# A change to a kernel

A Trainium2 kernel in raw Bass. Each change is traced through the code before it is run; then its result is given, and at the end why.

## The inputs

From the reference program:

~~~python
kernel_name = 'mk_adj_resnorm_d2_adj_r2_f76ee5'
~~~

The reference program's inputs, by name, type and shape:

~~~text
x: float32 [16, 512, 128]
adj: float32 [16, 512, 512]
nodemask: float32 [16, 512]
L0_gnn_weight: float32 [5, 128, 128]
L0_gnn_w_ih: float32 [384, 128]
L0_gnn_w_hh: float32 [384, 128]
L0_gnn_b_ih: float32 [384]
L0_gnn_b_hh: float32 [384]
L1_gnn_W1: float32 [5, 128, 256]
L1_gnn_b1: float32 [5, 256]
L1_gnn_W2: float32 [5, 256, 128]
L1_gnn_b2: float32 [5, 128]
L1_gnn_fusion_w: float32 [5]
~~~

## The kernel

This version passes the check below.

~~~python
from contextlib import ExitStack
import concourse.bass as bass
from concourse import mybir
ALU = mybir.AluOpType
ACT = mybir.ActivationFunctionType
AX_X = mybir.AxisListType.X
F32 = mybir.dt.float32
F16 = mybir.dt.float16
U32 = mybir.dt.uint32
P = 128
B, N, D = 16, 512, 128
L = 5
NI = N // P
K = B * L
LAST = K - B
GROUPS = [list(range(25)), [0, 1, 2, 3, 4, 5, 6, 7, 8], [0, 9, 10, 11, 12, 13, 14],
          [6, 7, 8, 12, 13, 14], [3, 4, 5, 9, 10, 11]]
G = len(GROUPS)
HID = 256
NH = HID // P
Q = 4
S = P // Q
NC = B // Q
EPS = 1e-5
WSCALE = 1024.0
UNSCALE = 1.0 / WSCALE
MIDDLE = (14, 62)
SEGMENTS = [0, (1, 13), 13, MIDDLE, 62, 63, 64, 65, 66, 67, 68, 69, 70, (71, 79), 79]
PARTS = [(0, 2), (2, 4)]
JOBS = G * len(PARTS)
PE_END = [("turn", 1), ("step", 80), ("turn", 2), ("step", 81)] + [
    ("turn", t) for t in range(3, JOBS + 3)]
ACT_END = [("turn", 1), ("step", 80), ("turn", 2), ("turn", 3), ("turn", 4), ("step", 81), ("step", 82)] + [
    ("turn", t) for t in range(5, JOBS + 2)]
DVE_END = [("step", 80), ("step", 81), ("turn", 3), ("step", 82), ("turn", 4), ("step", 83), ("turn", 5),
           ("turn", 6), ("normalise", 78), ("turn", 7), ("normalise", 79), ("turn", 8), ("stats", 0),
           ("turn", 9), ("out", 0)] + [
    ("turn", t) for t in range(10, JOBS + 4)] + [("stats", 1), ("out", 1)]
def walk(eng, iteration, before=None):
    for seg in SEGMENTS:
        if isinstance(seg, int):
            if before and seg in before:
                before[seg]()
            iteration(seg, seg)
        else:
            with eng.Fori(seg[0], seg[1] - 3, 4) as k0:
                for j in range(4):
                    iteration(k0 + j, seg[0] + j)
def finish(order, iteration, **parts):
    for what, n in order:
        if what == "step":
            iteration(n, n)
        else:
            parts[what](n)
def job_of(j):
    return (j % G, *PARTS[j // G])
def members_of(g, flat):
    rows = S if max(GROUPS[g]) >= S // 2 else S // 2
    return flat.rearrange("p (x n) -> p x n", n=S)[:, :, 0:rows]
def graph_of(k):
    return k % B if isinstance(k, int) else (k & (B - 1))
def layer_of(k):
    return k // B if isinstance(k, int) else (k >> 4)
def half(k):
    return k // 2 if isinstance(k, int) else (k >> 1)
def quarter(k):
    return k // 4 if isinstance(k, int) else (k >> 2)
def runs_of(members):
    runs = []
    for m in members:
        if runs and runs[-1][-1] == m - 1:
            runs[-1].append(m)
        else:
            runs.append([m])
    return runs
def one(i):
    return slice(i, i + 1) if isinstance(i, int) else bass.ds(i, 1)
def graph_net_kernel(nc, x, adj, nodemask, weight, w_ih, w_hh, b_ih, b_hh, W1, b1, W2, b2, fusion_w, out):
    ctx = ExitStack()
    with ctx:
        def sb(name, shape, dt):
            return ctx.enter_context(nc.sbuf_tensor(name, shape, dt))
        def pb(name, shape):
            return ctx.enter_context(nc.psum_tensor(name, shape, F32))
        def sem(name):
            return ctx.enter_context(nc.semaphore(name))
        A16 = sb("A16", [P, B, NI, N], F16)
        HT = sb("HT", [P, B, 2, N], F16)
        H = sb("H", [P, B, N], F32)
        AS = sb("AS", [P, 2, NI, N], F32)
        XS = sb("XS", [P, 4, NI, D], F32)
        NAT = sb("NAT", [P, 2, 2, NI, D], F16)
        AG = sb("AG", [P, 2, 2, N], F16)
        HF = sb("HF", [P, 2, N], F32)
        Y = sb("Y", [P, 4, NI, D], F32)
        R = sb("R", [P, N], F32)
        Z = sb("Z", [P, N], F32)
        T = sb("T", [P, N], F32)
        NN = sb("NN", [P, N], F32)
        E = sb("E", [P, N], F32)
        WC = sb("WC", [P, L, 2, 3, D], F16)
        WH = sb("WH", [P, 2, 3, D], F16)
        BRZ = sb("BRZ", [P, 2], F32)
        BHN = sb("BHN", [P, 1], F32)
        IDF = sb("IDF", [P, P], F32)
        I32 = sb("I32", [P, S], F32)
        rows_m, rows_i, rows_h, rows_1 = 0, B * NI, B * NI + 3, B * NI + 6
        ROWS = sb("ROWS", [rows_1 + G * NH, P], F32)
        COLS = sb("COLS", [P, rows_1 + G * NH], F32)
        MASK = COLS[:, 0:rows_i].rearrange("p (b i) -> p b i", b=B)
        BI = COLS[:, rows_i:rows_h]
        BH = COLS[:, rows_h:rows_1]
        B1 = COLS[:, rows_1:].rearrange("p (g j) -> p g j", g=G)
        ST = sb("ST", [P, NI, 6], F32)
        MV = sb("MV", [P, 4 + len(PARTS), NI, 2], F32)
        VE = sb("VE", [P, 4 + len(PARTS), NI + 1], F32)
        RS = sb("RS", [P, 4 + len(PARTS), NI + 1], F32)
        NB = sb("NB", [P, 4, NI], F32)
        NHALF = sb("NHALF", [P, G * NC], F32)
        BD = sb("BD", [P, G, NC, Q, S], F32)
        X1 = sb("X1", [P, NC, D], F32)
        CM = sb("CM", [P, G, S], F32)
        CMT = sb("CMT", [P, G, S], F32)
        FW = sb("FW", [P, G], F32)
        FS = sb("FS", [P, 4], F32)
        MS = sb("MS", [P, G], F32)
        DEG = sb("DEG", [P, 3, G * NC], F32)
        DG = [DEG[:, i, :] for i in range(3)]
        scr = A16[:, B - 4:B, :, :].rearrange("p b i n -> p (b i n)").bitcast(F32)
        off = [0]
        def scratch(n):
            off[0] += n
            assert off[0] <= 4 * NI * N // 2
            return scr[:, off[0] - n:off[0]]
        WL = scratch(L * D).rearrange("p (l e) -> p l e", l=L)
        WLT = scratch(L * D).rearrange("p (l e) -> p l e", l=L)
        WI = scratch(3 * D).rearrange("p (g e) -> p g e", g=3)
        WHS = scratch(3 * D).rearrange("p (g e) -> p g e", g=3)
        WIT = scratch(3 * D)
        y_flat = Y[:, :, :, :].rearrange("p s i d -> p (s i d)")
        y_end = G * NC * S
        AM = y_flat[:, 0:y_end].rearrange("p (g c m) -> p g c m", g=G, c=NC)
        AT = y_flat[:, y_end:2 * y_end].rearrange("p (g c m) -> p g c m", g=G, c=NC)
        AB = y_flat[:, 2 * y_end:2 * y_end + NC * S].rearrange("p (c m) -> p c m", c=NC)
        AMF = y_flat[:, 0:y_end].rearrange("p (x m) -> p x m", m=S)
        as_flat = AS[:, :, :, :].rearrange("p s i n -> p (s i n)")
        W1S = as_flat[:, 0:G * HID].rearrange("p (g e) -> p g e", g=G)
        W2S = as_flat[:, G * HID:2 * G * HID].rearrange("p (g j e) -> p g j e", g=G, j=NH)
        B2S = as_flat[:, 2 * G * HID:2 * G * HID + G * D].rearrange("p (g e) -> p g e", g=G)
        w_end = 2 * G * HID + G * D
        YM = as_flat[:, w_end:w_end + NI * D].rearrange("p (i d) -> p i d", i=NI)
        lateA = A16[:, :, :, :].rearrange("p b i n -> p (b i n)").bitcast(F32)
        YT = lateA[:, 0:G * N].rearrange("p (g n) -> p g n", g=G)
        H1 = lateA[:, G * N:3 * G * N].rearrange("p (g j n) -> p g j n", g=G, j=NH)
        S2 = lateA[:, 3 * G * N:4 * G * N].rearrange("p (g c e) -> p g c e", g=G, c=NC)
        U = lateA[:, 4 * G * N:(4 * G + 2) * N].rearrange("p (s c e) -> p s c e", s=2, c=NC)
        FU = lateA[:, (4 * G + 2) * N:(4 * G + 3) * N].rearrange("p (c e) -> p c e", c=NC)
        ZO = lateA[:, (4 * G + 3) * N:(4 * G + 4) * N].rearrange("p (c e) -> p c e", c=NC)
        pAG = pb("pAG", [P, N])
        pR = pb("pR", [P, N])
        pZ = pb("pZ", [P, N])
        pIN = pb("pIN", [P, N])
        pHN = pb("pHN", [P, N])
        pF = pb("pF", [P, N])
        pA2 = pb("pA2", [P, 2, N])
        MERGE = (pR, pF, pHN)
        ld_x = [sem(f"ld_x{i}") for i in range(4)]
        ld_a = [sem(f"ld_a{i}") for i in range(2)]
        ld_w = sem("ld_w")
        ld_r = sem("ld_r")
        ld_c = sem("ld_c")
        ld_f = sem("ld_f")
        ld_g = sem("ld_g")
        st_y = [sem(f"st_y{i}") for i in range(4)]
        st_z = sem("st_z")
        ident = sem("ident")
        masks0 = sem("masks0")
        prep_t = sem("prep_t")
        prep_v = sem("prep_v")
        prep_a = sem("prep_a")
        wsplit_l = sem("wsplit_l")
        w_hi = sem("w_hi")
        cols_v = sem("cols_v")
        fw_max = sem("fw_max")
        chain = sem("chain")
        deg_v = sem("deg_v")
        BD_STEPS = 4 + Q
        bd_p = sem("bd_p")
        am_p = sem("am_p")
        nat_hi = sem("nat_hi")
        nat_lo = sem("nat_lo")
        a_cast = sem("a_cast")
        turn = [sem(f"turn{i}") for i in range(2)]
        hm = sem("hm")
        ag_mm = sem("ag_mm")
        ag_hi = sem("ag_hi")
        ag_lo = sem("ag_lo")
        r_mm = sem("r_mm")
        in_mm = sem("in_mm")
        z_mm = sem("z_mm")
        sig_r = sem("sig_r")
        sig_z = sem("sig_z")
        t_v = sem("t_v")
        u_v = sem("u_v")
        n_a = sem("n_a")
        d_v = sem("d_v")
        e_v = sem("e_v")
        h_v = sem("h_v")
        h_hi = sem("h_hi")
        h_lo = sem("h_lo")
        f_mm = sem("f_mm")
        f_ym = sem("f_ym")
        f_y = sem("f_y")
        f_st = sem("f_st")
        f_mv = sem("f_mv")
        f_var = sem("f_var")
        f_rs = sem("f_rs")
        f_nb = sem("f_nb")
        f_on = sem("f_on")
        c_a = sem("c_a")
        c_ae = sem("c_ae")
        c_b = sem("c_b")
        c_be = sem("c_be")
        c_s = sem("c_s")
        c_se = sem("c_se")
        c_d = sem("c_d")
        c_u = sem("c_u")
        c_m = sem("c_m")
        c_f = sem("c_f")
        z_v = sem("z_v")
        z_p = sem("z_p")
        z_o = sem("z_o")
        block = ctx.enter_context(nc.Block())
        @block.sync
        def _(sp):
            def load_x(slot, b):
                sp.dma_start(XS[:, slot, :, :],
                             x[one(b), :, :].rearrange("b (i p) d -> p (b i) d", p=P)).then_inc(ld_x[slot], 16)
            def load_a(slot, b):
                sp.dma_start(AS[:, slot, :, :],
                             adj[one(b), :, :].rearrange("b (i p) n -> p (b i) n", p=P)).then_inc(ld_a[slot], 16)
            sp.dma_start(WI, w_ih.rearrange("(g c) d -> c g d", c=P)).then_inc(ld_w, 16)
            sp.dma_start(WHS, w_hh.rearrange("(g c) d -> c g d", c=P)).then_inc(ld_w, 16)
            sp.dma_start(WL, weight.rearrange("l d e -> d l e")).then_inc(ld_w, 16)
            load_a(0, 0)
            for row, src in ((rows_m, nodemask.rearrange("b (i p) -> (b i) p", p=P)),
                             (rows_i, b_ih.rearrange("(g p) -> g p", p=P)),
                             (rows_h, b_hh.rearrange("(g p) -> g p", p=P)),
                             (rows_1, b1.rearrange("g (j p) -> (g j) p", p=P))):
                sp.dma_start(ROWS[row:row + src.shape[0], :], src).then_inc(ld_r, 16)
            load_x(2, 2)
            load_x(3, 3)
            load_a(1, 1)
            def transpose_x(b, s):
                sp.wait_ge(nat_lo, b + 1)
                sp.dma_start_transpose(HT[:, one(b), :, :].rearrange("p b h (i n) -> p (b h i) n", i=NI),
                                       NAT[:, s % 2, :, :, :].rearrange("p h i d -> p (h i d)"))\
                    .then_inc(turn[s % 2], 16)
            def transpose_h(k, s, b):
                sp.wait_ge(ag_mm, k - 1)
                sp.dma_start_transpose(NAT[:, s % 2, :, :, :].rearrange("p h i d -> p (h i) d"),
                                       HT[:, one(b), :, :].rearrange("p b h n -> p (b h n)"))\
                    .then_inc(turn[s % 2], 16)
            def next_a(k, s):
                sp.wait_ge(a_cast, k - 1)
                load_a(s % 2, k)
            def next_x(k, s):
                sp.wait_ge(nat_lo, k - 3)
                load_x(s % 4, k)
            def late_loads():
                for b in range(4):
                    sp.wait_ge(nat_lo, B - 3 + b)
                    load_x(b, b)
                for q in range(Q):
                    sp.dma_start(AB[S * q:S * q + S, :, :],
                                 adj.rearrange("(c q) n m -> q n c m", q=Q)[q, 0:S, :, 0:S]).then_inc(ld_c, 16)
                sp.wait_ge(a_cast, B)
                sp.dma_start(W1S, W1.rearrange("g d e -> d g e")).then_inc(ld_g, 16)
                sp.dma_start(W2S, W2.rearrange("g (j h) e -> h g j e", j=NH)).then_inc(ld_g, 16)
                sp.dma_start(B2S, b2.partition_broadcast(P)).then_inc(ld_g, 16)
            def store_y(b, slot):
                sp.wait_ge(f_on, b + 1)
                sp.dma_start(out[one(b), S:P, :].rearrange("b p d -> p (b d)"),
                             Y[S:P, slot, 0, :]).then_inc(st_y[slot], 16)
                sp.dma_start(out[one(b), P:N, :].rearrange("b (i p) d -> p (b i) d", p=P),
                             Y[:, slot, 1:NI, :]).then_inc(st_y[slot], 16)
            def next_x_again(f, slot):
                sp.wait_ge(f_y, f + 1)
                load_x(slot, f + 4)
            transpose_x(0, 0)
            transpose_x(1, 1)
            for b in range(2, 5):
                next_a(b, b)
            for b in range(4, 6):
                next_x(b, b)
            for b in range(2, 4):
                transpose_x(b, b)
                next_a(b + 3, b + 3)
                next_x(b + 4, b + 4)
            with sp.Fori(4, 9, 4) as b0:
                for j in range(4):
                    transpose_x(b0 + j, j)
                    next_a(b0 + j + 3, j + 3)
                    next_x(b0 + j + 4, j + 4)
            for b in range(12, B):
                transpose_x(b, b)
                if b + 3 < B:
                    next_a(b + 3, b + 3)
            for i in range(2):
                sp.wait_ge(turn[i], 16 * (B // 2))
            with sp.Fori(1, L - 1) as l:
                with sp.Fori(0, B - 3, 4) as b0:
                    for j in range(4):
                        transpose_h(l * B + b0 + j, j, b0 + j)
            late_loads()
            for b in range(8):
                transpose_h(LAST + b, b, b)
                if b >= 5:
                    next_x_again(b - 5, b - 5)
            with sp.Fori(8, B - 3, 4) as b0:
                for j in range(4):
                    transpose_h(b0 + LAST + j, j, b0 + j)
                    store_y(b0 - 8 + j, j)
                    next_x_again(b0 - 5 + j, (j + 3) % 4)
            next_x_again(B - 5, 3)
            for f in range(8, B):
                store_y(f, f % 4)
            for part, (c0, c1) in enumerate(PARTS):
                sp.wait_ge(z_o, part + 1)
                for q in range(Q):
                    sp.dma_start(out.rearrange("(c q) n d -> q n c d", q=Q)[q, 0:S, c0:c1],
                                 ZO[S * q:S * q + S, c0:c1, :]).then_inc(st_z, 16)
            for slot in range(4):
                sp.wait_ge(st_y[slot], 32 * (B // 4))
            sp.wait_ge(st_z, 16 * Q * len(PARTS))
        @block.gpsimd
        def _(pool):
            nc.gpsimd.memset(IDF[:, :], 0.0).then_inc(ident, 1)
            pool.wait_ge(ident, 1)
            nc.gpsimd.affine_select(out=IDF[:, :], in_=IDF[:, :], compare_op=ALU.not_equal, fill=1.0,
                                    base=0, pattern=[[-1, P]], channel_multiplier=1).then_inc(ident, 1)
            nc.gpsimd.memset(NHALF[:, :], -0.5)
            nc.gpsimd.memset(CM[:, :, :], 0.0).then_inc(masks0, 1)
            pool.wait_ge(masks0, 1)
            for g, members in enumerate(GROUPS):
                for run in runs_of(members):
                    last = nc.gpsimd.memset(CM[:, g, run[0]:run[-1] + 1], 1.0)
            last.then_inc(masks0, 1)
            def natural_lo(k, s):
                pool.wait_ge(nat_hi, k + 1)
                nc.gpsimd.tensor_tensor(NAT[:, s % 2, 1, :, :], XS[:, s % 4, :, :], NAT[:, s % 2, 0, :, :],
                                        ALU.subtract).then_inc(nat_lo, 1)
            def iteration(k, s):
                if LAST <= s - 1 < K - 1:
                    pool.wait_ge(n_a, k)
                    pool.wait_ge(h_v, k - 1)
                    nc.gpsimd.tensor_tensor(E[:, :], H[:, one(graph_of(k - 1)), :], NN[:, :],
                                            ALU.subtract).then_inc(d_v, 1)
                if s + 3 < B:
                    natural_lo(k + 3, s + 3)
                if s + 2 < B:
                    b = graph_of(k + 2)
                    pool.wait_ge(turn[s % 2], 16 * (half(k + 2) + 1))
                    nc.gpsimd.tensor_tensor(H[:, one(b), :], HT[:, one(b), 0, :], HT[:, one(b), 1, :],
                                            ALU.add).then_inc(hm, 1)
                if LAST <= s - 3 < K - 1:
                    f, slot = k - 3 - LAST, (s - 3) % 4
                    pool.wait_ge(f_ym, f + 1)
                    if s - 3 >= LAST + 4:
                        pool.wait_ge(st_y[slot], 32 * quarter(f))
                    pool.wait_ge(ld_x[slot], 16 * (B // 4) + 16 * (quarter(f) + 1))
                    nc.gpsimd.tensor_tensor(Y[:, slot, :, :], YM[:, :, :], XS[:, slot, :, :],
                                            ALU.add).then_inc(f_y, 1)
                if LAST <= s - 4 < K:
                    f, w = k - 4 - LAST, (s - 4) % 4
                    pool.wait_ge(f_var, f + 1)
                    nc.gpsimd.tensor_tensor(RS[:, w, :], VE[:, w, :], NHALF[:, 0:NI + 1], ALU.pow).then_inc(f_rs, 1)
            natural_lo(0, 0)
            natural_lo(1, 1)
            natural_lo(2, 2)
            for b in range(2):
                pool.wait_ge(turn[b], 16)
                nc.gpsimd.tensor_tensor(H[:, b, :], HT[:, b, 0, :], HT[:, b, 1, :], ALU.add).then_inc(hm, 1)
            def prepare_adjacency():
                g_ = nc.gpsimd
                n = [0]
                def link(ins):
                    n[0] += 1
                    ins.then_inc(bd_p, 1)
                    pool.wait_ge(bd_p, n[0])
                pool.wait_ge(ld_c, 16 * Q)
                for g in range(G):
                    last = g_.tensor_tensor(AM[:, g, :, :], AB[:, :, :],
                                            CM[:, g:g + 1, :].to_broadcast([P, NC, S]), ALU.mult)
                link(last)
                link(g_.tensor_tensor(AMF, AMF, I32[:, None, :].to_broadcast([P, G * NC, S]), ALU.add))
                g_.memset(BD[:, :, :, :, :].rearrange("p g c q s -> p (g c q s)"), 0.0).then_inc(am_p, 1)
                pool.wait_ge(deg_v, 1)
                link(g_.tensor_tensor(DG[1], DG[0], NHALF[:, :], ALU.pow))
                link(g_.tensor_tensor(DG[2], DG[2], DG[1], ALU.mult))
                g_.tensor_tensor(AMF, AMF, DG[2][:, :, None].to_broadcast([P, G * NC, S]), ALU.mult).then_inc(am_p, 1)
                pool.wait_ge(deg_v, 2)
                pool.wait_ge(am_p, 2)
                for q in range(Q):
                    rows = slice(S * q, S * q + S)
                    link(g_.tensor_tensor(BD[rows, :, :, q, :].rearrange("p g c s -> p (g c) s"),
                                            AT[rows, :, :, :].rearrange("p g c m -> p (g c) m"),
                                            DG[2][rows, :, None].to_broadcast([S, G * NC, S]), ALU.mult))
                assert n[0] == BD_STEPS
            walk(pool, iteration, {62: prepare_adjacency})
            for k in range(K, K + 4):
                iteration(k, k)
            for part, (c0, c1) in enumerate(PARTS):
                pool.wait_ge(z_v, 3 * part + 3)
                nc.gpsimd.tensor_tensor(RS[:, 4 + part, c0:c1], VE[:, 4 + part, c0:c1], NHALF[:, c0:c1],
                                        ALU.pow).then_inc(z_p, 1)
        @block.tensor
        def _(pe):
            mm = nc.tensor.matmul
            pe.wait_ge(ident, 2)
            pe.wait_ge(ld_w, 16 * 3)
            for g in range(3):
                nc.tensor.transpose(pR[:, g * D:(g + 1) * D], WI[:, g, :], IDF[:, :])
            last = None
            for g in range(3):
                last = nc.tensor.transpose(pZ[:, g * D:(g + 1) * D], WHS[:, g, :], IDF[:, :])
            last.then_inc(prep_t, 1)
            for l in range(4):
                nc.tensor.transpose(pIN[:, l * D:(l + 1) * D], WL[:, l, :], IDF[:, :])
            nc.tensor.transpose(pHN[:, 0:D], WL[:, 4, :], IDF[:, :]).then_inc(prep_t, 1)
            def aggregate(k, s):
                b = graph_of(k)
                if s < B - 1:
                    pe.wait_ge(nat_lo, k + 1)
                    pe.wait_ge(a_cast, k + 1)
                else:
                    if s == B - 1:
                        pe.wait_ge(nat_lo, B)
                        pe.wait_ge(a_cast, B)
                    pe.wait_ge(turn[s % 2], 16 * (half(k) + 1))
                if s > 1:
                    pe.wait_ge(ag_lo, k - 1)
                for h in range(2):
                    for i in range(NI):
                        last = mm(pA2[:, s % 2, :], NAT[:, s % 2, h, i, :], A16[:, one(b), i, :],
                                  start=(h == 0 and i == 0), stop=(h == 1 and i == NI - 1))
                last.then_inc(ag_mm, 1)
            def split_product(bank, w_hi, w_lo, v_hi, v_lo, start, stop):
                mm(bank[:, :], w_hi, v_hi, start=start, stop=False)
                mm(bank[:, :], w_hi, v_lo, start=False, stop=False)
                return mm(bank[:, :], w_lo, v_hi, start=False, stop=stop)
            def gates(k, s, between):
                b = graph_of(k)
                l = layer_of(k) if MIDDLE[0] <= s < MIDDLE[1] else s // B
                ht = [HT[:, one(b), h, :] for h in range(2)]
                pe.wait_ge(turn[s % 2], 16 * (half(k) + 1))
                if s > 0:
                    pe.wait_ge(t_v, k)
                split_product(pHN, WH[:, 0, 2, :], WH[:, 1, 2, :], ht[0], ht[1], True, True)
                if s > 0:
                    pe.wait_ge(sig_r, k)
                split_product(pR, WH[:, 0, 0, :], WH[:, 1, 0, :], ht[0], ht[1], True, False)
                if s > 0:
                    pe.wait_ge(sig_z, k)
                split_product(pZ, WH[:, 0, 1, :], WH[:, 1, 1, :], ht[0], ht[1], True, False)
                between()
                ag = [AG[:, s % 2, h, :] for h in range(2)]
                def wc(h, g):
                    if isinstance(l, int):
                        return WC[:, l, h, g, :]
                    return WC[:, one(l), h, g, :].rearrange("p l d -> p (l d)")
                pe.wait_ge(ag_lo, k + 1)
                split_product(pR, wc(0, 0), wc(1, 0), ag[0], ag[1], False, True).then_inc(r_mm, 1)
                if s > 0:
                    pe.wait_ge(u_v, k)
                split_product(pIN, wc(0, 2), wc(1, 2), ag[0], ag[1], True, True).then_inc(in_mm, 1)
                split_product(pZ, wc(0, 1), wc(1, 1), ag[0], ag[1], False, True).then_inc(z_mm, 1)
            def back(k, s):
                pe.wait_ge(h_v, k + 1)
                if s > LAST:
                    pe.wait_ge(f_ym, k - LAST)
                for i in range(NI):
                    last = nc.tensor.transpose(pF[:, i * P:(i + 1) * P], HF[:, s % 2, i * P:(i + 1) * P], IDF[:, :])
                last.then_inc(f_mm, 1)
            def iteration(k, s):
                if s + 1 < K:
                    aggregate(k + 1, s + 1)
                if s < K:
                    gates(k, s, lambda: back(k - 2, s - 2) if s - 2 >= LAST else None)
                elif s - 2 < K:
                    back(k - 2, s - 2)
            pe.wait_ge(prep_v, 1)
            for l in range(L):
                if l == 2:
                    pe.wait_ge(prep_v, 2)
                if l >= 3:
                    pe.wait_ge(wsplit_l, l - 2)
                mm(MERGE[l % 3][:, 0:3 * D], WLT[:, l, :], WIT, start=True, stop=True).then_inc(prep_t, 1)
            pe.wait_ge(ld_r, 16 * 4)
            rows = ROWS.shape[0]
            nc.tensor.transpose(pIN[:, 0:rows], ROWS[:, :], IDF[0:rows, 0:rows]).then_inc(prep_t, 1)
            aggregate(0, 0)
            pe.wait_ge(cols_v, 1)
            banks_s, banks_d = (pHN, pIN), (pA2[:, 0, :], pA2[:, 1, :])
            def conv_a(j):
                g, c0, c1 = job_of(j)
                if j == 0:
                    pe.wait_ge(ld_g, 48)
                    pe.wait_ge(bd_p, BD_STEPS)
                if g == 0:
                    pe.wait_ge(f_nb, Q * c1)
                if j >= 1:
                    pe.wait_ge(c_ae, j)
                for c in range(c0, c1):
                    last = mm(members_of(g, pAG[:, c * P:(c + 1) * P]), X1[:, c, :],
                              members_of(g, BD[:, g, c, :, :].rearrange("p q n -> p (q n)")),
                              start=True, stop=True)
                last.then_inc(c_a, 1)
            def conv_b(j):
                g, c0, c1 = job_of(j)
                pe.wait_ge(c_ae, j + 1)
                if j == 0:
                    pe.wait_ge(sig_z, K)
                for h, bank in enumerate((pR, pZ)):
                    if j >= 1:
                        pe.wait_ge(c_be, NH * (j - 1) + h + 1)
                    mm(members_of(g, bank[:, c0 * P:c1 * P]), W1S[:, g, h * P:(h + 1) * P],
                       members_of(g, YT[:, g, c0 * P:c1 * P]), start=True, stop=True).then_inc(c_b, 1)
            def conv_s(j):
                g, c0, c1 = job_of(j)
                pe.wait_ge(c_be, NH * (j + 1))
                if j == 0:
                    pe.wait_ge(u_v, K)
                if j >= 2:
                    pe.wait_ge(c_se, j - 1)
                bank = banks_s[j % 2]
                for c in range(c0, c1):
                    for h in range(NH):
                        last = mm(bank[:, c * P:(c + 1) * P], H1[:, g, h, c * P:(c + 1) * P], W2S[:, g, h, :],
                                  start=(h == 0), stop=(h == NH - 1))
                last.then_inc(c_s, 1)
            def conv_d(j):
                g, c0, c1 = job_of(j)
                pe.wait_ge(c_se, j + 1)
                if j >= 2:
                    pe.wait_ge(c_u, j - 1)
                bank = banks_d[j % 2]
                for c in range(c0, c1):
                    last = mm(bank[:, c * P:(c + 1) * P], BD[:, g, c, :, :].rearrange("p q n -> p (q n)"),
                              S2[:, g, c, :], start=True, stop=True)
                last.then_inc(c_d, 1)
            def turn_of(t):
                for fn, lag in (((conv_b, 1), (conv_s, 2), (conv_a, 0), (conv_d, 3)) if t != G else
                                ((conv_b, 1), (conv_s, 2), (conv_d, 3), (conv_a, 0))):
                    if 0 <= t - lag < JOBS:
                        fn(t - lag)
            walk(pe, iteration, {K - 1: lambda: turn_of(0)})
            finish(PE_END, iteration, turn=turn_of)
        @block.scalar
        def _(act):
            def natural_hi(k, s):
                act.wait_ge(ld_x[s % 4], 16 * (quarter(k) + 1))
                if s >= 2:
                    act.wait_ge(ag_mm, k - 1)
                    act.wait_ge(turn[s % 2], 16 * half(k))
                nc.scalar.activation(NAT[:, s % 2, 0, :, :], XS[:, s % 4, :, :], ACT.Copy).then_inc(nat_hi, 1)
            def aggregated_hi(k, s):
                act.wait_ge(ag_mm, k + 1)
                if s >= 2:
                    act.wait_ge(z_mm, k - 1)
                nc.scalar.activation(AG[:, s % 2, 0, :], pA2[:, s % 2, :], ACT.Copy).then_inc(ag_hi, 1)
            def state_hi(k, s):
                act.wait_ge(h_v, k + 1)
                b = graph_of(k)
                nc.scalar.activation(HT[:, one(b), 0, :], H[:, one(b), :], ACT.Copy).then_inc(h_hi, 1)
            def normalise(k, s):
                act.wait_ge(f_nb, k - LAST + 1)
                w = s % 4
                for i in range(NI):
                    last = nc.scalar.activation(Y[:, s % 4, i, :], Y[:, s % 4, i, :], ACT.Identity,
                                                bias=NB[:, w, i:i + 1], scale=RS[:, w, i:i + 1])
                last.then_inc(f_on, 1)
            def iteration(k, s):
                if s + 1 < K:
                    aggregated_hi(k + 1, s + 1)
                if s + 3 < B:
                    natural_hi(k + 3, s + 3)
                if LAST <= s - 5 < K:
                    normalise(k - 5, s - 5)
                if s < K:
                    act.wait_ge(r_mm, k + 1)
                    if s > 0:
                        act.wait_ge(t_v, k)
                    nc.scalar.activation(R[:, :], pR[:, :], ACT.Sigmoid, bias=BRZ[:, 0:1], scale=UNSCALE)\
                        .then_inc(sig_r, 1)
                if s < K:
                    if 0 <= s - 1 < LAST:
                        state_hi(k - 1, s - 1)
                    act.wait_ge(z_mm, k + 1)
                    if s > 0:
                        act.wait_ge(e_v, k)
                    nc.scalar.activation(Z[:, :], pZ[:, :], ACT.Sigmoid, bias=BRZ[:, 1:2], scale=UNSCALE)\
                        .then_inc(sig_z, 1)
                    act.wait_ge(u_v, k + 1)
                    if s > 0:
                        act.wait_ge(h_v, k)
                    nc.scalar.activation(NN[:, :], T[:, :], ACT.Tanh, bias=BI[:, 2:3], scale=UNSCALE)\
                        .then_inc(n_a, 1)
            act.dma_start(FW[:, :], fusion_w.partition_broadcast(P)).then_inc(ld_f, 16)
            for b in range(2):
                act.dma_start(XS[:, b, :, :], x[b, :, :].rearrange("(i p) d -> p i d", p=P)).then_inc(ld_x[b], 16)
            act.wait_ge(fw_max, 1)
            nc.scalar.activation(FW[:, :], FW[:, :], ACT.Exp, bias=FS[:, 0:1], scale=1.0).then_inc(prep_a, 1)
            natural_hi(0, 0)
            natural_hi(1, 1)
            act.wait_ge(prep_t, 1)
            nc.scalar.activation(WH[:, 0, :, :].rearrange("p g d -> p (g d)"), pZ[:, 0:3 * D], ACT.Copy,
                                 scale=WSCALE).then_inc(w_hi, 1)
            for l in range(L):
                act.wait_ge(prep_t, 3 + l)
                nc.scalar.activation(WC[:, l, 0, :, :].rearrange("p g d -> p (g d)"), MERGE[l % 3][:, 0:3 * D],
                                     ACT.Copy, scale=WSCALE).then_inc(w_hi, 1)
            aggregated_hi(0, 0)
            natural_hi(2, 2)
            act.wait_ge(cols_v, 1)
            def turn_of(t):
                if 0 <= t - 1 < JOBS:
                    j = t - 1
                    g, c0, c1 = job_of(j)
                    for h, bank in enumerate((pR, pZ)):
                        act.wait_ge(c_b, NH * j + h + 1)
                        nc.scalar.activation(members_of(g, H1[:, g, h, c0 * P:c1 * P]),
                                             members_of(g, bank[:, c0 * P:c1 * P]), ACT.Relu,
                                             bias=B1[:, g, h:h + 1]).then_inc(c_be, 1)
                if 0 <= t - 2 < JOBS:
                    j = t - 2
                    g, c0, c1 = job_of(j)
                    act.wait_ge(c_s, j + 1)
                    nc.scalar.activation(S2[:, g, c0:c1, :].rearrange("p c e -> p (c e)"),
                                         (pHN, pIN)[j % 2][:, c0 * P:c1 * P], ACT.Copy).then_inc(c_se, 1)
                if 0 <= t < JOBS:
                    g, c0, c1 = job_of(t)
                    act.wait_ge(c_a, t + 1)
                    nc.scalar.activation(members_of(g, YT[:, g, c0 * P:c1 * P]),
                                         members_of(g, pAG[:, c0 * P:c1 * P]), ACT.Copy).then_inc(c_ae, 1)
            walk(act, iteration, {K - 1: lambda: turn_of(0)})
            finish(ACT_END, iteration, turn=turn_of)
        @block.vector
        def _(dve):
            v = nc.vector
            links = [0]
            def link(ins):
                links[0] += 1
                ins.then_inc(chain, 1)
                dve.wait_ge(chain, links[0])
            def cast_adjacency(k, s):
                dve.wait_ge(ld_a[s % 2], 16 * (half(k) + 1))
                v.tensor_scalar(A16[:, one(graph_of(k)), :, :].rearrange("p b i n -> p (b i n)"),
                                AS[:, s % 2, :, :].rearrange("p i n -> p (i n)"), 0.0, None,
                                ALU.not_equal).then_inc(a_cast, 1)
            def aggregated_lo(k, s):
                dve.wait_ge(ag_hi, k + 1)
                v.tensor_tensor(AG[:, s % 2, 1, :], pA2[:, s % 2, :], AG[:, s % 2, 0, :], ALU.subtract).then_inc(ag_lo, 1)
            dve.wait_ge(ld_f, 16)
            link(v.tensor_reduce(FS[:, 1:2], FW[:, :], AX_X, ALU.max))
            v.tensor_scalar(FS[:, 0:1], FS[:, 1:2], -1.0, None, ALU.mult).then_inc(fw_max, 1)
            dve.wait_ge(prep_a, 1)
            link(v.tensor_reduce(FS[:, 2:3], FW[:, :], AX_X, ALU.add))
            link(v.reciprocal(FS[:, 3:4], FS[:, 2:3]))
            link(v.tensor_scalar(FW[:, :], FW[:, :], FS[:, 3:4], None, ALU.mult))
            dve.wait_ge(prep_t, 1)
            v.tensor_copy(WIT, pR[:, 0:3 * D])
            dve.wait_ge(prep_t, 2)
            v.tensor_copy(WLT[:, 0:4, :].rearrange("p l d -> p (l d)"), pIN[:, :]).then_inc(prep_v, 1)
            v.tensor_copy(WLT[:, 4, :], pHN[:, 0:D])
            def split_lo(dst_hi, dst_lo, bank):
                src = bank[:, 0:3 * D].rearrange("p (g d) -> p g d", g=3)
                return v.scalar_tensor_tensor(out=dst_lo, in0=src, scalar=WSCALE, in1=dst_hi,
                                              op0=ALU.mult, op1=ALU.subtract)
            dve.wait_ge(w_hi, 1)
            split_lo(WH[:, 0, :, :], WH[:, 1, :, :], pZ).then_inc(prep_v, 1)
            for l in range(L):
                dve.wait_ge(w_hi, 2 + l)
                split_lo(WC[:, l, 0, :, :], WC[:, l, 1, :, :], MERGE[l % 3]).then_inc(wsplit_l, 1)
                if l == 1:
                    cast_adjacency(0, 0)
            dve.wait_ge(prep_t, 3 + L)
            link(v.tensor_copy(COLS[:, :], pIN[:, 0:COLS.shape[1]]))
            v.tensor_tensor(BRZ[:, :], BI[:, 0:2], BH[:, 0:2], ALU.add)
            v.tensor_scalar(BHN[:, :], BH[:, 2:3], WSCALE, None, ALU.mult).then_inc(cols_v, 1)
            aggregated_lo(0, 0)
            cast_adjacency(1, 1)
            cast_adjacency(2, 2)
            for q in range(Q):
                v.tensor_copy(I32[S * q:S * q + S, :], IDF[S * q:S * q + S, S * q:S * q + S])
            def residual_stats(k, s):
                if LAST <= s - 3 < K:
                    f = k - 3 - LAST
                    dve.wait_ge(f_y, f + 1)
                    for i in range(NI):
                        last = v.bn_stats(ST[:, i, :], Y[:, (s - 3) % 4, i, :])
                    last.then_inc(f_st, 1)
            def layer_norm_scale(k, s):
                if LAST <= s - 4 < K:
                    f, w, n = k - 4 - LAST, (s - 4) % 4, (s - 4) % 4
                    dve.wait_ge(f_rs, f + 1)
                    v.scalar_tensor_tensor(out=NB[:, w, :], in0=MV[:, w, :, 0], scalar=-1.0, in1=RS[:, w, 0:NI],
                                           op0=ALU.mult, op1=ALU.mult)
                    v.tensor_scalar(X1[S * n:S * n + S, one(quarter(f)), :], Y[0:S, n, 0:1, :],
                                    MV[0:S, w, 0, 0:1], RS[0:S, w, NI:NI + 1],
                                    ALU.subtract, ALU.mult).then_inc(f_nb, 1)
            def iteration(k, s):
                if 0 <= s - 1 < K:
                    j, b = k - 1, graph_of(k - 1)
                    h_in = H[:, one(b), :]
                    h_out = H[:, one(b), :] if s - 1 < LAST else HF[:, (s - 1) % 2, :]
                    if s - 1 < LAST or s - 1 == K - 1:
                        dve.wait_ge(n_a, j + 1)
                    if s < B - 1:
                        dve.wait_ge(hm, B if s == B - 2 else j + 1)
                    if s - 1 < LAST or s - 1 == K - 1:
                        v.tensor_tensor(E[:, :], h_in, NN[:, :], ALU.subtract).then_inc(d_v, 1)
                if s + 1 < K:
                    aggregated_lo(k + 1, s + 1)
                if 0 <= s - 1 < K:
                    dve.wait_ge(d_v, j + 1)
                    dve.wait_ge(sig_z, j + 1)
                    v.tensor_tensor(E[:, :], E[:, :], Z[:, :], ALU.mult).then_inc(e_v, 1)
                if 0 <= s - 1 < K:
                    dve.wait_ge(e_v, j + 1)
                    if s - 1 >= LAST + 2:
                        dve.wait_ge(f_mm, j - LAST - 1)
                    v.tensor_tensor(h_out, E[:, :], NN[:, :], ALU.add).then_inc(h_v, 1)
                if s < K:
                    residual_stats(k, s)
                if s < K:
                    dve.wait_ge(sig_r, k + 1)
                    if s > 0:
                        dve.wait_ge(n_a, k)
                    v.scalar_tensor_tensor(out=T[:, :], in0=pHN[:, :], scalar=BHN[:, 0:1], in1=R[:, :],
                                           op0=ALU.add, op1=ALU.mult).then_inc(t_v, 1)
                if s < K:
                    dve.wait_ge(t_v, k + 1)
                    dve.wait_ge(in_mm, k + 1)
                    v.tensor_tensor(T[:, :], pIN[:, :], T[:, :], ALU.add).then_inc(u_v, 1)
                if 0 <= s - 1 < LAST:
                    b = graph_of(k - 1)
                    dve.wait_ge(h_hi, k)
                    v.tensor_tensor(HT[:, one(b), 1, :], H[:, one(b), :], HT[:, one(b), 0, :],
                                    ALU.subtract).then_inc(h_lo, 1)
                if LAST <= s - 2 < K:
                    f = k - 2 - LAST
                    dve.wait_ge(f_mm, f + 1)
                    if s - 2 > LAST:
                        dve.wait_ge(f_y, f)
                    v.tensor_tensor(YM[:, :, :], pF[:, :].rearrange("p (i d) -> p i d", i=NI),
                                    MASK[:, one(f), :].rearrange("p b i -> p i b").to_broadcast([P, NI, D]), ALU.mult).then_inc(f_ym, 1)
                if s - 2 == K - 1:
                    slot = (s - 2) % 4
                    dve.wait_ge(f_ym, B)
                    dve.wait_ge(f_y, B - 1)
                    dve.wait_ge(ld_x[slot], 16 * (B // 2))
                    dve.wait_ge(st_y[slot], 32 * (B // 4 - 1))
                    v.tensor_tensor(Y[:, slot, :, :], YM[:, :, :], XS[:, slot, :, :], ALU.add).then_inc(f_y, 1)
                if s >= K:
                    residual_stats(k, s)
                if s + 3 < B:
                    cast_adjacency(k + 3, s + 3)
                if LAST <= s - 3 < K:
                    dve.wait_ge(f_st, k - 2 - LAST)
                if s < K:
                    layer_norm_scale(k, s)
                if LAST <= s - 3 < K:
                    f, w = k - 3 - LAST, (s - 3) % 4
                    for i in range(NI):
                        last = v.bn_aggr(MV[:, w, i, :], ST[:, i, :])
                    last.then_inc(f_mv, 1)
                    dve.wait_ge(f_mv, f + 1)
                    v.tensor_scalar(VE[:, w, 0:NI], MV[:, w, :, 1], 1.0 + EPS, EPS * EPS, ALU.mult, ALU.add)
                    v.tensor_scalar(VE[:, w, NI:NI + 1], MV[:, w, 0:1, 1], EPS, None, ALU.add).then_inc(f_var, 1)
                if s >= K:
                    layer_norm_scale(k, s)
            def sum_degrees():
                dve.wait_ge(am_p, 1)
                link(v.tensor_reduce(DG[0], AMF, AX_X, ALU.add))
                link(v.tensor_scalar(DG[2], DG[0], 0.0, None, ALU.is_equal))
                v.tensor_tensor(DG[0], DG[0], DG[2], ALU.add)
                link(v.tensor_scalar(DG[1], DG[2], -1.0, 1.0, ALU.mult, ALU.add))
                v.tensor_copy(DG[2], DG[1]).then_inc(deg_v, 1)
            def transpose_adjacency():
                dve.wait_ge(am_p, 2)
                v.transpose(AT.rearrange("p g c m -> p (g c m)").bitcast(U32),
                            AM.rearrange("p g c m -> p (g c m)").bitcast(U32)).then_inc(deg_v, 1)
                link(v.transpose(CMT[:, :, :].bitcast(U32).rearrange("p g s -> p (g s)"),
                                 CM[:, :, :].bitcast(U32).rearrange("p g s -> p (g s)")))
                v.tensor_tensor(MS[:, :], FW[:, :], CMT[:, :, 0], ALU.mult)
            def turn_of(t):
                if 0 <= t - 3 < JOBS:
                    j = t - 3
                    g, c0, c1 = job_of(j)
                    dve.wait_ge(c_d, j + 1)
                    if j >= 2:
                        dve.wait_ge(c_f, j - 1)
                    u = U[:, j % 2, c0:c1, :]
                    v.tensor_tensor(u, pA2[:, j % 2, c0 * P:c1 * P].rearrange("p (c e) -> p c e", e=D),
                                    B2S[:, g:g + 1, :].to_broadcast([P, c1 - c0, D]), ALU.add).then_inc(c_u, 1)
                if 0 <= t - 4 < JOBS:
                    i = t - 4
                    g, c0, c1 = job_of(i)
                    fused = FU[:, c0:c1, :]
                    dve.wait_ge(c_m, i + 1)
                    if i > 0:
                        dve.wait_ge(c_f, i)
                    v.tensor_tensor(fused, X1[:, c0:c1, :] if g == 0 else fused, U[:, i % 2, c0:c1, :],
                                    ALU.add).then_inc(c_f, 1)
                if 0 <= t - 3 < JOBS:
                    g, c0, c1 = job_of(j)
                    dve.wait_ge(c_u, j + 1)
                    v.tensor_scalar(u, u, 0.0, MS[:, g:g + 1], ALU.max, ALU.mult).then_inc(c_m, 1)
            def normalise(k):
                f, w = k - LAST, k % 4
                dve.wait_ge(f_on, f)
                for i in range(NI):
                    last = v.tensor_scalar(Y[:, w, i, :], Y[:, w, i, :], MV[:, w, i, 0:1], RS[:, w, i:i + 1],
                                           ALU.subtract, ALU.mult)
                last.then_inc(f_on, 1)
            def stats_of(part):
                c0, c1 = PARTS[part]
                dve.wait_ge(c_f, G * (part + 1))
                for c in range(c0, c1):
                    last = v.bn_stats(ST[:, c, :], FU[:, c, :])
                last.then_inc(z_v, 1)
                dve.wait_ge(z_v, 3 * part + 1)
                for c in range(c0, c1):
                    last = v.bn_aggr(MV[:, 4 + part, c, :], ST[:, c, :])
                last.then_inc(z_v, 1)
                dve.wait_ge(z_v, 3 * part + 2)
                v.tensor_scalar(VE[:, 4 + part, c0:c1], MV[:, 4 + part, c0:c1, 1], EPS, None, ALU.add).then_inc(z_v, 1)
            def out_of(part):
                c0, c1 = PARTS[part]
                dve.wait_ge(z_p, part + 1)
                for c in range(c0, c1):
                    last = v.tensor_scalar(ZO[:, c, :], FU[:, c, :], MV[:, 4 + part, c, 0:1], RS[:, 4 + part, c:c + 1],
                                           ALU.subtract, ALU.mult)
                last.then_inc(z_o, 1)
            walk(dve, iteration, {63: sum_degrees, 64: transpose_adjacency})
            finish(DVE_END, iteration, turn=turn_of, normalise=normalise, stats=stats_of,
                   out=out_of)
_INS = ['x', 'adj', 'nodemask', 'L0_gnn_weight', 'L0_gnn_w_ih', 'L0_gnn_w_hh', 'L0_gnn_b_ih', 'L0_gnn_b_hh',
        'L1_gnn_W1', 'L1_gnn_b1', 'L1_gnn_W2', 'L1_gnn_b2', 'L1_gnn_fusion_w']
def kernel(**inputs):
    import numpy as _np
    import concourse.bacc as _bacc
    from concourse.bass_utils import run_bass_kernel_spmd as _run
    nc = _bacc.Bacc("TRN2", target_bir_lowering=False, num_devices=1)
    arrays, args = {}, []
    for name in _INS:
        a = _np.ascontiguousarray(inputs[name])
        arrays[f"in_{name}_dram"] = a
        args.append(nc.dram_tensor(f"in_{name}_dram", a.shape, mybir.dt.from_np(a.dtype), kind="ExternalInput").ap())
    args.append(nc.dram_tensor("out_dram", (B, N, D), F32, kind="ExternalOutput").ap())
    graph_net_kernel(nc, *args)
    r = _run(nc, [arrays], core_ids=[0])
    return r.results[0]["out_dram"]
~~~

## The check

Each version is built for the chip and then run in the instruction-level simulator with its race detector on. The run must end, and the outputs must be finite and agree with the reference within bounds. A version can fail by a data race, a semaphore race, a deadlock, NaN or inf, wrong values, a read of memory that it has not written, or a refusal by the build. The simulator fills memory that was never written with NaN and refuses most reads of bytes that still belong to an earlier tile. The race detector takes semaphore waits and drains, with what follows from them, as order. Queue order serves between TensorE's matmuls and transposes, except in the row-tile case below; on another engine it does not order a compute instruction's write after an earlier compute instruction's read, whatever the distance. It also counts as data races, when nothing orders them, two engines on one PSUM bank and 32-partition quadrant, reads included; two matmuls from different row tiles of one tiling mode into one bank and quadrant; and two Pool instructions in which different Q7 cores both read or both write the same 16 partitions, the cores being counted from each operand's start partition. A wait on an engine's compute instruction covers its earlier compute instructions. Most reads of SBUF or PSUM bytes last written under another tensor's name are refused, padding included.

## Change 1, to the kernel above

~~~diff
--- before.py
+++ after.py
@@ -26,16 +26,16 @@
 UNSCALE = 1.0 / WSCALE
 MIDDLE = (14, 62)
 SEGMENTS = [0, (1, 13), 13, MIDDLE, 62, 63, 64, 65, 66, 67, 68, 69, 70, (71, 79), 79]
-PARTS = [(0, 2), (2, 4)]
+PARTS = [(0, 2), (2, 3), (3, 4)]
 JOBS = G * len(PARTS)
-PE_END = [("turn", 1), ("step", 80), ("turn", 2), ("step", 81)] + [
-    ("turn", t) for t in range(3, JOBS + 3)]
-ACT_END = [("turn", 1), ("step", 80), ("turn", 2), ("turn", 3), ("turn", 4), ("step", 81), ("step", 82)] + [
-    ("turn", t) for t in range(5, JOBS + 2)]
+PE_END = [("turn", 1), ("step", 80), ("turn", 2), ("step", 81)] + [("turn", t) for t in range(3, JOBS + 3)]
+ACT_END = [("turn", 1), ("step", 80), ("turn", 2), ("turn", 3), ("turn", 4), ("turn", 5), ("step", 81), ("turn", 6),
+           ("turn", 7), ("step", 82)] + [("turn", t) for t in range(8, JOBS + 2)]
 DVE_END = [("step", 80), ("step", 81), ("turn", 3), ("step", 82), ("turn", 4), ("step", 83), ("turn", 5),
-           ("turn", 6), ("normalise", 78), ("turn", 7), ("normalise", 79), ("turn", 8), ("stats", 0),
-           ("turn", 9), ("out", 0)] + [
-    ("turn", t) for t in range(10, JOBS + 4)] + [("stats", 1), ("out", 1)]
+           ("turn", 6), ("turn", 7), ("normalise", 78), ("turn", 8), ("stats", 0), ("turn", 9), ("out", 0),
+           ("turn", 10), ("normalise", 79)] + [("turn", t) for t in range(11, 14)] + [
+    ("stats", 1), ("turn", 14), ("out", 1)] + [
+    ("turn", t) for t in range(15, JOBS + 4)] + [("stats", 2), ("out", 2)]
 def walk(eng, iteration, before=None):
     for seg in SEGMENTS:
         if isinstance(seg, int):
@@ -550,8 +550,7 @@
                               S2[:, g, c, :], start=True, stop=True)
                 last.then_inc(c_d, 1)
             def turn_of(t):
-                for fn, lag in (((conv_b, 1), (conv_s, 2), (conv_a, 0), (conv_d, 3)) if t != G else
-                                ((conv_b, 1), (conv_s, 2), (conv_d, 3), (conv_a, 0))):
+                for fn, lag in ((conv_b, 1), (conv_s, 2), (conv_a, 0), (conv_d, 3)):
                     if 0 <= t - lag < JOBS:
                         fn(t - lag)
             walk(pe, iteration, {K - 1: lambda: turn_of(0)})
~~~

### Trace

1. Hunks, in order.
- `PARTS` goes from two to three ranges, (0,2), (2,3), (3,4). `JOBS` goes from 10 to 15. Touched through `len(PARTS)`: `MV`, `VE`, `RS` rows (6 to 7), the part loops in sync and Pool, and the `st_z` total.
- `PE_END` is reformatted only: turns 3..17.
- `ACT_END`: step 81 follows turn 5, step 82 follows turn 7, then turns 8..16.
- `DVE_END`: normalise 78, normalise 79, stats and out are moved; stats 2 and out 2 are added; turns run to 18.
- PE `turn_of`: the special order at t == G is gone, so conv_a always precedes conv_d.

2. Job mapping. `job_of(j)` gives `(j % 5, *PARTS[j // 5])`. Job 0 is (0,0,2), job 5 is (0,2,3), job 10 is (0,3,4), job 14 is (4,3,4). Indices stay inside the four columns. A one-column slice of 128 goes through `members_of` as x = 4 blocks of 32, keeping 16 or 32 rows, so shapes match between `YT`, `pAG`, `pR` and `H1`. S2 and U one-column views are 128 elements on both sides.

3. Space. The rows grow by 32 bytes in `MV` and 20 each in `VE` and `RS`, 72 in all. Is the limit near? A16 65536, HT and H 65536, AS 16384, XS and Y 16384, NAT, AG and HF 12288, five gate buffers 10240, WC and WH 9216, BD 10240: 205824. X1 2048, CM and CMT 1280, IDF, I32 and ROWS 1152, COLS 320, ST 96, MV 224, VE and RS 280, NB 64, NHALF 80, BRZ and BHN 12, FW, FS, MS and DEG 296 add 5852. Total 211676 against about 208 KiB (224 KiB less 16 KiB of DMA scratch, per the Trainium skill's SBUF page). There are about 1,200 bytes left; padding each small tensor even to 128 bytes costs about 1060. It fits.

4. conv_a gate. `pe.wait_ge(f_nb, Q * c1)` gives 8, 12 and 16 for jobs 0, 5 and 10. `f_nb` reaches f+1 at step f+68, so 12 comes at step 79 and 16 at step 83. Job 5 reads `X1[:, 2, :]`, written by f = 8..11, whose incrementing writes are the 9th to the 12th. Later writes at steps 80..83 go to column 3, disjoint bytes. Job 10 needs all 16. Right thresholds.

5. Does moving conv_a(5) ahead of conv_d(2) make a cycle? In turn 5 PE waits c_ae >= 5 (ACT turn 4) and f_nb >= 12 (inside the walk). DVE reaches turn 3 after step 81, needing only conv_d(0) from PE turn 3. Nothing there awaits conv_d(2) to release conv_a(5).
Job 10: DVE needs conv_d(0) and conv_d(1), issued in PE turns 3 and 4, before it reaches step 83; PE turn 10 comes later. Closed by PE order.

6. ACT order. ACT turn 5 needs c_b of job 4, c_s of job 3 and c_a of job 5, all before conv_d(2) in PE turn 5. Step 81 runs normalise(76), f_nb >= 13, from DVE step 80. Turn 6 needs PE past conv_d(2), which waits c_u >= 1 from DVE turn 3. DVE reaches turn 3 through step 81, which waits `st_y[slot]` at 96, hence f_on >= 12; that is ACT step 80, still after turn 1. ACT turn 7 needs PE past conv_d(3), c_u >= 2, DVE turn 4. Step 82 needs f_nb >= 14, DVE step 81. None of these DVE points waits on f_on 13 or 14.

7. DVE order. normalise(78) waits f_on >= 14, produced by ACT step 82 after ACT turn 7; PE turn 7 before conv_d(4) needs ACT turn 6 and nothing past DVE turn 4. DVE turn 7 itself needs conv_d(4): c_se >= 5 (ACT turn 6), c_u >= 3 (DVE turn 5). Then normalise(78). PE turn 8 needs c_ae >= 8 and c_be from ACT turn 7; conv_d(5) needs c_u >= 4, DVE turn 6. Turn 8 proceeds. No loop.

8. stats counts. c_f after turn t is t-3 capped at 15. stats 0 needs 5: turn 8 precedes it. stats 1 needs 10: turn 13 precedes it. stats 2 needs 15: turn 18 is the last. z_v waits are 3*part+1 and 3*part+2; Pool waits 3, 6, 9. out 0, 1 and 2 wait z_p 1, 2, 3 from the Pool tail, whose iteration 83 depends only on DVE step 82. Then sync waits z_o 1, 2, 3 and finally `16 * Q * len(PARTS)` = 192, matching 12 stores. normalise(79) after out 0 delays store_y(15) and the stores behind it on sync, on which nothing earlier waits.

9. Same-engine hazards of the moved normalise. It writes `Y[:, w]` in place on DVE after `bn_stats` and the X1 read of the same bytes; queue order is no cover. Step 82 waits f_st >= 16, covering bn_stats. The X1 reads at steps 82 and 83 precede turns 4 and 5, whose own `dve.wait_ge(c_u, j + 1)` covers them. `MV` slots 2 and 3 and `RS` have final values for f = 14, 15; f_mv and f_rs were waited on. f_on: ACT's 14 increments all precede DVE's, so each wait has one meaning.
Delayed ACT steps 81 and 82 read NB and RS slots 0 and 1 (f = 12, 13), never rewritten. Slot 3 (f = 11) is read at step 80 and guarded through st_y before f = 15.

10. PSUM banks with 15 jobs. pAG is guarded by c_ae >= j; pR and pZ by c_be per half; pHN and pIN by c_se >= j-1; pA2 halves by c_u >= j-1. Each is by bank, not column, so a part change inside a bank still waits for the previous reader. `start=True` clears bits only over finished columns; each conv_s h pair completes before the next c.

11. DVE buffers. `U[:, j % 2]` waits c_f >= j-1, covering the fused read of job j-2 though its columns may differ. FU is chained by c_f >= i. Jobs 5 and 10 seed FU columns 2 and 3 from X1 at turns 9 and 14, after step 83, with c_u waits between. ST in stats reuses slots whose bn_aggr reads were covered by the f_mv waits. ST columns 2 and 3, ZO and `MV` rows 5 and 6 are written before being read.

12. Weighing. No fault was found. The riskiest new access is conv_a(5) reading X1 column 2 while DVE still writes column 3, closed by `pe.wait_ge(f_nb, Q * c1)`. The next is the three-engine tail order, which traces without a cycle. The forecast is that the version passes.

Verdict before the run: it passes the check (chance of passing: 90 in 100).

### Result

The version passed the check.

## Why change 1 passed

A near version deadlocked:

~~~text
DeadlockException: Deadlock detected!
simulate(): machine quiescent with 22 timeline(s) still parked — deadlock:
  Core 0: DVE waits for ACT, ACT waits for PE, PE waits for DVE.
  The program has branches, so an instruction said to be still to come may never run.
  Core 0: DVE is stuck at I-4383 (EventSemaphore, just before kernel.py:740): sig_r (Sem141) is 79 and must be >= 80. ACT I-3345 (Activation, kernel.py:594) would add 1, but comes 6 instructions after I-3337, where ACT is stuck.
  Core 0: ACT is stuck at I-3337 (Activation, kernel.py:644): c_a (Sem160) is 0
~~~

From that version to this one:

~~~diff
--- before.py
+++ after.py
@@ -27,14 +27,14 @@
 MIDDLE = (14, 62)
 SEGMENTS = [0, (1, 13), 13, MIDDLE, 62, 63, 64, 65, 66, 67, 68, 69, 70, (71, 79), 79]
-PARTS = [(0, 3), (3, 4)]
+PARTS = [(0, 2), (2, 3), (3, 4)]
 JOBS = G * len(PARTS)
-PE_END = [("turn", 1), ("step", 80), ("turn", 2), ("step", 81)] + [
-    ("turn", t) for t in range(3, JOBS + 3)]
-ACT_END = [("turn", 1), ("step", 80), ("turn", 2), ("turn", 3), ("turn", 4), ("step", 81), ("step", 82)] + [
-    ("turn", t) for t in range(5, JOBS + 2)]
+PE_END = [("turn", 1), ("step", 80), ("turn", 2), ("step", 81)] + [("turn", t) for t in range(3, JOBS + 3)]
+ACT_END = [("turn", 1), ("step", 80), ("turn", 2), ("turn", 3), ("turn", 4), ("turn", 5), ("step", 81), ("turn", 6),
+           ("turn", 7), ("step", 82)] + [("turn", t) for t in range(8, JOBS + 2)]
 DVE_END = [("step", 80), ("step", 81), ("turn", 3), ("step", 82), ("turn", 4), ("step", 83), ("turn", 5),
-           ("turn", 6), ("normalise", 78), ("turn", 7), ("normalise", 79), ("turn", 8), ("stats", 0),
-           ("turn", 9), ("out", 0)] + [
-    ("turn", t) for t in range(10, JOBS + 4)] + [("stats", 1), ("out", 1)]
+           ("turn", 6), ("turn", 7), ("normalise", 78), ("turn", 8), ("stats", 0), ("turn", 9), ("out", 0),
+           ("turn", 10), ("normalise", 79)] + [("turn", t) for t in range(11, 14)] + [
+    ("stats", 1), ("turn", 14), ("out", 1)] + [
+    ("turn", t) for t in range(15, JOBS + 4)] + [("stats", 2), ("out", 2)]
 def walk(eng, iteration, before=None):
     for seg in SEGMENTS:
@@ -551,6 +551,5 @@
                 last.then_inc(c_d, 1)
             def turn_of(t):
-                for fn, lag in (((conv_b, 1), (conv_s, 2), (conv_a, 0), (conv_d, 3)) if t != G else
-                                ((conv_b, 1), (conv_s, 2), (conv_d, 3), (conv_a, 0))):
+                for fn, lag in ((conv_b, 1), (conv_s, 2), (conv_a, 0), (conv_d, 3)):
                     if 0 <= t - lag < JOBS:
                         fn(t - lag)
~~~

The place easiest to break is the gate of `conv_a`: `pe.wait_ge(f_nb, Q * c1)`. Job 0 runs in `turn_of(0)`, which the walks of PE and ACT place before step `K - 1`, that is 79. With `(0, 2)` as first range it asks for `f_nb` 8. `layer_norm_scale` brings 8 (f = 7) at DVE step 75, so the gate opens. Jobs 5 and 10 ask for 12 and 16, which come at DVE steps 79 and 83, while PE meets them only in turns 5 and 10.

The near version began with `(0, 3)`, so job 0 asked for 12. The twelfth increment lies in DVE step 79, behind `dve.wait_ge(sig_r, k + 1)`. The message shows DVE there: `sig_r` is 79 and must be 80. ACT I-3345 would add it, but ACT is stuck earlier at I-3337 with `c_a` at 0, in turn 0. The message does not print PE's instruction; it is likely the `f_nb` wait.

The deciding line is therefore `PARTS = [(0, 2), (2, 3), (3, 4)]`: the first range ends at column 2, as in the passing kernel. The rule comes from the code: a threshold must be reachable before the step that its waiter precedes. The rewritten end lists keep the extra jobs in a feasible order.

On a chip. No chip run of this version is shown, and a pass in the simulator leaves that open.

The trace in hindsight. The forecast was right. Steps 4 and 5 decided it: thresholds 8, 12 and 16, with 12 at DVE step 79 and 16 at step 83, recount correctly, and PE reaches jobs 5 and 10 after what those counts need. Step 4 left unsaid that 8 comes at step 75, before turn 0; that is the very gate the near version broke. Steps 6 and 7 close the tail order for ACT and DVE. The byte total of 211676 in step 3 recounts. The pass settles the tail-order doubt in step 12 in the simulator only.

To carry over. When work is split into ranges whose wait threshold grows with the range's end, find the producer step that brings each threshold and check that the waiter's place in every engine's order does not hold that step back, the first range above all.
